# A change to a kernel

A Trainium2 kernel in raw Bass. Each change is traced through the code before it is run; then its result is given, and at the end why.

## The inputs

From the reference program:

~~~python
kernel_name = 'mk_xattn_seq_d2_seqx_r4_7a4cc7'
~~~

The reference program's inputs, by name, type and shape:

~~~text
x: float32 [2, 1024, 256]
ctx_768: float32 [2, 77, 192]
L0_xattn_wq1: float32 [256, 1024]
L0_xattn_wk1: float32 [256, 1024]
L0_xattn_wv1: float32 [256, 1024]
L0_xattn_wo1: float32 [1024, 256]
L0_xattn_bo1: float32 [256]
L0_xattn_wq2: float32 [256, 1024]
L0_xattn_wk2: float32 [192, 1024]
L0_xattn_wv2: float32 [192, 1024]
L0_xattn_wo2: float32 [1024, 256]
L0_xattn_bo2: float32 [256]
L0_xattn_w_ff1: float32 [256, 2048]
L0_xattn_b_ff1: float32 [2048]
L0_xattn_w_ff2: float32 [1024, 256]
L0_xattn_b_ff2: float32 [256]
L0_xattn_g1: float32 [256]
L0_xattn_b1: float32 [256]
L0_xattn_g2: float32 [256]
L0_xattn_b2: float32 [256]
L0_xattn_g3: float32 [256]
L0_xattn_b3: float32 [256]
L1_xattn_ln1_g: float32 [256]
L1_xattn_ln1_b: float32 [256]
L1_xattn_ln2_g: float32 [256]
L1_xattn_ln2_b: float32 [256]
L1_xattn_ln3_g: float32 [256]
L1_xattn_ln3_b: float32 [256]
L1_xattn_sa_wq: float32 [256, 1024]
L1_xattn_sa_wk: float32 [256, 1024]
L1_xattn_sa_wv: float32 [256, 1024]
L1_xattn_sa_wo: float32 [1024, 256]
L1_xattn_sa_bo: float32 [256]
L1_xattn_ca_wq: float32 [256, 1024]
L1_xattn_ca_wk: float32 [192, 1024]
L1_xattn_ca_wv: float32 [192, 1024]
L1_xattn_ca_wo: float32 [1024, 256]
L1_xattn_ca_bo: float32 [256]
L1_xattn_ff_w1: float32 [256, 2048]
L1_xattn_ff_b1: float32 [2048]
L1_xattn_ff_w2: float32 [1024, 256]
L1_xattn_ff_b2: float32 [256]
~~~

## The kernel

This version passes the check below. Parts that the changes do not touch are left out, as marked.

~~~python
import collections
from contextlib import ExitStack
import numpy as np
import concourse.bass as bass
from concourse import mybir
from concourse.alu_op_type import AluOpType as ALU
F32 = mybir.dt.float32
F16 = mybir.dt.float16
ACT = mybir.ActivationFunctionType
AX = mybir.AxisListType
P = 128
BATCH, TOKENS, DIM = 2, 1024, 256
LAYERS = 2
ROUNDS = LAYERS * BATCH
HEADS, DH = 16, 64
INNER = HEADS * DH
CTX, CTX_DIM = 77, 192
FF = 4 * DIM
EPS = 1e-5
PAIRS = HEADS // 2
TILES = TOKENS // P
KC = DIM // P
BLK = 512
BLKS = TOKENS // BLK
W_SCALE = 64.0
W_BACK = 1.0 / W_SCALE
SM_SCALE = DH ** -0.5
Q_BACK = W_BACK * SM_SCALE
VW = 2 * DH + 1
OUT_W = DH + 1
HALF = TILES // 2
KEY_STEPS = TILES // 2
PIECE = 1024
FF_CHUNKS = FF // P
PIECES = 10
GROUPS = TILES // 2
X_HEADS = HEADS // 2
X_HALF = X_HEADS * CTX
X_TILES = 5
X_ROWS = 124
# ... lines 41 to 43 left out
X_RING, X_LAG = 4, 2
X_PARTS = [(i, h) for i in range(X_TILES) for h in range(X_HEADS)
# ... lines 46 to 49 left out
CTX_COLS = 186
def x_offset(i):
    return i * X_STRIDE % CTX
def x_parts(j):
    half, i = divmod(j, X_TILES)
# ... lines 55 to 71 left out
def x_merges(n):
    if n < 3:
        return []
    block, d = divmod(n - 3, X_STEPS)
    return [(block, p) for p in x_pairs(d)]
# ... lines 77 to 83 stand in the diff
def taken(steps):
    return [s for step in steps for s in (step, take(step))]
RING, LAG = 4, 3
SHIFT_STEPS = 4, 1
POLISHED = ((1, 2, 4, 5, 6), (1, 3, 4, 5, 7))
# ... lines 89 to 95 stand in the diff
    return [Step("k", b, par, 0, ahead) for b in range(BLKS)]
def values(par, ahead):
    return [Step("v", b, par, 0, ahead) for b in range(2)]
def maxima(par, head):
    first = [Step("arrive", 0, par, 0, 0)] if head == 0 else []
    tiles = [[Step("max", (t, h), par, head, 0) for h in range(BLKS)] for t in range(TILES)]
    tiles[0] = first + tiles[0]
    for half in range(2):
        last = (half + 1) * HALF - 1
        tiles[last] = tiles[last] + [Step("combine", half, par, head, 0)]
# ... lines 106 to 112 left out
def low(s, par, head, unit):
# ... lines 114 to 119 left out
def self_unit(pair, head):
    par, last, first = pair % 2, pair == PAIRS - 1, pair == 0
    nxt, behind = (((par, 1), (1 - par, 0)), ((1 - par, 0), (1 - par, 1)))[head]
    prv = (par, 0) if head == 1 else (1 - par, 1)
    before = head == 1 or not first
    after = (1 - head) if last else 2
# ... lines 126 to 133 left out
        for at, step in zip((0, 1, 2, 4), queries(1 - par, 1) + key_blocks(1 - par, 1)):
            placed[at].append(step)
    elif not last:
        for at, step in zip((1, 3), values(1 - par, 1)):
# ... lines 138 to 164 left out
    for s in range(TILES):
# ... lines 166 to 171 left out
        spread = [peaks[1:2], peaks[2:3], peaks[3:]] if len(peaks) > 2 else [[], peaks[1:], []]
# ... lines 173 to 194 left out
    for name, part in (("q0", q[:1]), ("k0", k[:1]), ("q1 k1", q[1:] + k[1:]), ("v0", v[:1])):
# ... lines 196 to 203 left out
    par = (PAIRS - 1) % 2
# ... lines 205 to 210 left out
HIGHS = sum(ALL[k] for k in HIGH)
class Pace:
# ... lines 213 to 216 left out
    def walk(self, do, until=None):
        while self.next < len(STEPS):
            s = STEPS[self.next]
            self.next += 1
            if s.kind == "mark":
                if s.step == until:
                    return
                continue
            if s.kind == "unit":
                self.unit = s.par, s.head
                self.at, self.units = self.units // 2, self.units + 1
            do(s, self.at + s.ahead)
            self.passed[s.kind] += 1
    def here(self, *kinds):
        return sum(self.passed[k] for k in kinds)
    def n(self, *kinds, times=1):
        return (self.round * sum(ALL[k] for k in kinds) + self.here(*kinds)) * times
    def pairs(self, times=1):
# ... lines 235 to 243 left out
    def lows(self, step):
        unit = self.here("unit") - self.back(step)
        by_pool = self.polished(step)
        def mine(u, until=TILES):
# ... lines 248 to 251 left out
        return step.step in polished(self.here("unit") - self.back(step))
def build(nc, io):
    ctx = ExitStack()
    with ctx:
        def sb(name, shape, dtype=F32):
            return ctx.enter_context(nc.sbuf_tensor(name, shape, dtype))
        def ps(name, columns):
            return ctx.enter_context(nc.psum_tensor(name, [P, columns], F32))
        def sem(name):
            return ctx.enter_context(nc.semaphore(name))
# ... lines 262 to 280 left out
        ident16 = sb("ident16", [P, P], F16)
# ... lines 282 to 291 left out
        cT = [[sb(f"cT{b}{i}", [P, 2, CTX_COLS], F16) for i in range(2)] for b in range(BATCH)]
# ... lines 293 to 296 left out
        raw = [sb(f"raw_{e}", [P, PIECE]) for e in ("even", "odd")]
        wp = {kind: sb(f"wp{kind}", [P, 2, 6, P], F16) for kind in "SC"}
        m_at = 6 * PIECE
        wide = [sb(f"wide{i}", [P, m_at + M_WIDTH], F16) for i in range(2)]
        m_all = [w[:, m_at:m_at + M_WIDTH].rearrange("p (c n) -> p c n", c=KC) for w in wide]
        staged = [[sb(f"staged_{a}{i}", [P, TOKENS], F16) for i in range(2)] for a in "qk"]
        qa = [[sb(f"qa{p}{i}", [P, TOKENS], F16) for i in range(2)] for p in range(2)]
        qb = [[sb(f"qb{p}{i}", [P, TOKENS], F16) for i in range(2)] for p in range(2)]
        ka = [[sb(f"ka{p}{i}", [P, TOKENS], F16) for i in range(2)] for p in range(2)]
        kb = [[sb(f"kb{p}{i}", [P, TOKENS], F16) for i in range(2)] for p in range(2)]
        vals = [sb(f"vals{p}", [P, TILES, 2, VW], F16) for p in range(2)]
# ... lines 308 to 315 stand in the diff
        x_next = prob32[:, 2:4, :].rearrange("p s (t d) -> p (s t) d", d=DIM)
        gelu32 = prob32[:, :, 0:BLK]
        inner32 = prob32[:, :, BLK:2 * BLK]
        kd = [sb(f"kd{i}", [P, 2 * CTX], F16) for i in range(2)]
        xv = sb("xv", [P, 2 * len(X_PARTS), VW], F16)
# ... lines 321 to 337 stand in the diff
        params_loaded = sem("params_loaded")
        ctx_high = sem("ctx_high")
        ctx_split = sem("ctx_split")
        raw_loaded = [sem(f"raw_loaded_{e}") for e in ("even", "odd")]
        raw_used = [sem(f"raw_used_{e}") for e in ("even", "odd")]
        raw_scaled = [sem(f"raw_scaled_{e}") for e in ("even", "odd")]
# ... lines 344 to 380 left out
        CREDIT = 1
        held = sem("held")
        block = ctx.enter_context(nc.Block())
        def hold(eng, sem_, value):
            eng.wait_ge(sem_, value)
            eng.sem_inc(held, 1)
        @block.sync
        def _(sp):
            fetched = [0]
            def fetch(g, kind, n):
# ... lines 391 to 393 left out
                if kind == "W":
                    dest, source = raw[e][:, :], io["pieces"][l * PIECES + n, :, :]
                else:
                    dest, source = raw[e][:, 0:6 * P], io["pairs"][(2 * l + (kind == "C")) * PAIRS + n, :, :]
                if i >= 2:
                    sp.wait_ge(raw_used[e], i // 2)
                sp.dma_start(dest, source).then_inc(raw_loaded[e], 16)
            def store(g):
                sp.wait_ge(y_free, (g + 1) * (3 * TILES) + 2)
                sp.dma_start(io["out"][g % BATCH, :, :].rearrange("(t p) d -> p t d", p=P),
                             x[:, :, :]).then_inc(x_stored, 16)
            def load_next(g):
                source = io["x"] if g < BATCH else io["out"]
                sp.dma_start(x_next, source[g % BATCH, :, :].rearrange("(t p) d -> p t d", p=P))\
                  .then_inc(next_loaded, 16)
            def load_rows(l):
                sp.dma_start(rows[:, :, :], io["rows"][bass.ds(l, 1), :, :]
                             .to_broadcast([P, 3, DIM])).then_inc(rows_loaded, 16)
# ... lines 412 to 432 stand in the diff
                        if n < PAIRS:
                            fetch(g, kind, n)
                        elif g + 1 < ROUNDS:
                            fetch(g + 1, kind, n - PAIRS)
                    elif step.kind == "reload" and g:
                        sp.wait_ge(x_stored, g * 16 + CREDIT)
# ... lines 439 to 461 stand in the diff
                pace.walk(do)
            sp.sem_inc(x_stored, CREDIT)
            sp.sem_inc(a.head0_ready, CREDIT)
            sp.sem_inc(a.head1_ready, CREDIT)
            sp.sem_inc(a.row_ready, CREDIT)
            def load_first(p):
                sp.dma_start(x_next[:, 2 * p:2 * (p + 1), :],
                             io["x"][0, 2 * p * P:2 * (p + 1) * P, :].rearrange("(t p) d -> p t d", p=P))\
                  .then_inc(first_loaded[p], 16)
            load_first(0)
            load_first(1)
            fetch(0, "S", 0)
# ... lines 474 to 479 stand in the diff
            load_rows(0)
            fetch(0, "S", 1)
            fetch(0, "W", 0)
            for g in range(ROUNDS):
# ... lines 484 to 486 left out
                if g + 1 < ROUNDS:
                    hold(sp, y_full, g * (3 * TILES) + TILES + 1)
# ... lines 489 to 491 left out
                if g + 1 < ROUNDS:
                    fetch(g + 1, "S", 1)
                    fetch(g + 1, "W", 0)
                    if (g + 1) % BATCH == 0:
                        sp.wait_ge(bias_added, (g + 1) * 3 + CREDIT)
                        load_rows((g + 1) // BATCH)
            for p in range(GROUPS):
                sp.wait_ge(y_free, (ROUNDS * 3 - 1) * TILES + 2 * (p + 1) + 2)
# ... lines 500 to 502 left out
            sp.wait_ge(x_stored, (ROUNDS - 1 + GROUPS) * 16 + CREDIT)
        @block.gpsimd
        def _(pool):
            pool.memset(ident[:, :], 0.0).then_inc(consts_ready, 1)
            pool.memset(eps[:, :], EPS).then_inc(consts_ready, 1)
            pool.memset(minus_half[:, :], -0.5).then_inc(consts_ready, 1)
            pool.wait_ge(consts_ready, 3)
            pool.affine_select(out=ident[:, :], in_=ident[:, :], compare_op=ALU.not_equal, fill=1.0,
                               base=0, pattern=[[-1, P]], channel_multiplier=1).then_inc(consts_ready, 1)
            def constants():
                pool.memset(spread32, 1.0).then_inc(consts_ready, 1)
                pool.memset(mask_full, W_BACK).then_inc(consts_ready, 1)
                pool.wait_ge(consts_ready, 6)
                pool.affine_select(out=spread32, in_=spread32, compare_op=ALU.is_ge, fill=0.0,
                                   base=0, pattern=[[1, X_HALF]], channel_multiplier=-CTX).then_inc(consts_ready, 1)
                for n, (i, h) in enumerate(X_PARTS):
                    before = i * X_STRIDE - h * CTX
                    pool.affine_select(out=mask_full[:, n:n + 1], in_=mask_full[:, n:n + 1], compare_op=ALU.is_ge,
                                       fill=0.0, base=min(before, -1) if i else before, pattern=[[0, 1]],
                                       channel_multiplier=1).then_inc(consts_ready, 1)
                pool.wait_ge(consts_ready, 7 + len(X_PARTS))
                pool.tensor_copy(ident16[:, :], ident[:, :]).then_inc(consts_ready, 1)
                pool.affine_select(out=spread32, in_=spread32, compare_op=ALU.is_ge, fill=0.0,
                                   base=CTX - 1, pattern=[[-1, X_HALF]], channel_multiplier=CTX)\
                    .then_inc(consts_ready, 1)
                for n, (i, h) in enumerate(X_PARTS):
                    pool.affine_select(out=mask[:, n:n + 1], in_=mask_full[:, n:n + 1], compare_op=ALU.is_ge,
                                       fill=0.0, base=(h + 1) * CTX - 1 - i * X_STRIDE, pattern=[[0, 1]],
# ... lines 531 to 537 stand in the diff
                e = i % 2
                hold(pool, raw_loaded[e], (i // 2 + 1) * 16)
# ... lines 540 to 554 stand in the diff
            def split_piece(n):
                at = n % 8
                high, low = [w[:, at * PIECE:(at + 1) * PIECE] for w in wide]
                split(lambda e: raw[e][:, :], high, low, piece_split)
            def norm(index, p):
                two = slice(2 * p, 2 * p + 2)
                pool.wait_ge(moments_ready, index * TILES + 2 * (p + 1))
                pool.tensor_tensor(var_eps[:, two], mean_var[:, two, 1], eps[:, :], ALU.add)\
                    .then_inc(var_ready, 1)
                pool.wait_ge(var_ready, index * GROUPS + (p + 1))
                pool.tensor_tensor(rstd[:, two], var_eps[:, two], minus_half[:, :], ALU.pow)\
                    .then_inc(rstd_ready, 1)
# ... lines 567 to 575 left out
            def attention(g):
                pace = Pace(g)
                def do(step, pair):
# ... lines 579 to 591 left out
                    elif step.kind == "polish":
                        slot = pace.slot(step)
                        pool.wait_ge(a.exp_done, pace.tiles(step) + SCORE_RING)
                        pool.tensor_tensor(prob[1][:, slot, :], prob32[:, slot, :],
                                           prob[0][:, slot, :], ALU.subtract).then_inc(a.polished, 1)
                pace.walk(do)
            def cross(g):
                def polish(n):
                    slot = n % X_RING
                    pool.wait_ge(xexp_done, g * X_ALL + n + 1)
                    pool.tensor_tensor(prob[1][0:X_ROWS, slot, :], prob32[0:X_ROWS, slot, :],
                                       prob[0][0:X_ROWS, slot, :], ALU.subtract).then_inc(xpolished, 1)
                for n in range(X_ALL):
                    if x_by_pool(n):
                        polish(n)
                    if n == 1:
                        add_bias(g * 3 + 1, 1)
                    elif n == 3:
                        hold(pool, y_full, g * (3 * TILES) + TILES)
                        split_piece(8)
# ... lines 612 to 623 stand in the diff
                for p in range(GROUPS):
                    norm(g * 3 + 1, p)
                cross(g)
                for p in range(GROUPS):
                    norm(g * 3 + 2, p)
                add_bias(g * 3 + 2, 2)
                if g + 1 < ROUNDS:
                    for p in range(GROUPS):
                        norm(g * 3 + 3, p)
# ... lines 633 to 636 left out
        def _(pe):
            pe.sem_inc(a.scores_full, CREDIT)
# ... lines 639 to 643 left out
            def attention(g):
                pace = Pace(g)
                b = g % BATCH
                def bank():
                    n = pace.here(*HIGH)
                    if n >= len(first_high):
                        pe.wait_ge(a.work_free, pace.n(*HIGH) + HIGH_RING)
                    elif n >= 4:
                        pe.wait_ge(a.work_free, pace.n(*HIGH) - 3 + HIGH_RING)
# ... lines 653 to 655 left out
                def next_peak():
                    pe.wait_ge(a.peak_free, pace.n(*PEAK) + 1)
                    return self_peaks[pace.here(*PEAK) % PEAK_RING]
                def weight(kind, c, column):
                    return [wp[kind][:, part, column + (c if column == 0 else 2 * c), :] for part in range(2)]
                def do(step, pair):
# ... lines 662 to 695 left out
                    elif step.kind == "cv":
                        out = bank()
                        for k, i in enumerate(sorted({i for i, h in X_PARTS if h // 2 == pair % HALF})):
                            cols = slice(x_offset(i), x_offset(i) + X_ROWS)
                            for c in range(2):
                                last = three(out[0:X_ROWS, k * P:(k + 1) * P],
                                             [cT[b][part][:, c, cols] for part in range(2)],
                                             weight("C", c, 3), c == 0, c == 1)
                        last.then_inc(a.work_full, 1)
                    elif step.kind == "arrive":
                        pe.wait_ge(a.head0_ready, pace.n("arrive", times=8 * MOVES) + (8 * MOVES + CREDIT))
                    elif step.kind == "max":
                        if head == 1 and s == (0, 0):
# ... lines 709 to 722 stand in the diff
                        elif pace.here("score") == 1 and g:
                            pe.wait_ge(y_free, g * (3 * TILES) + 2)
                        pe.wait_ge(a.exp_done, pace.n("score") + 1)
                        out = scores[pace.here("score") % SCORE_RING]
                        q = slice(s // KEY_STEPS * BLK, (s // KEY_STEPS + 1) * BLK)
                        parts = [(slice(k * P, (k + 1) * P), slice(i * BLK, (i + 1) * BLK))
                                 for i in range(2) for k in (2 * (s % KEY_STEPS) + i,)]
                        for keys, at in parts:
                            pe.matmul(out[:, at], ka[par][head][:, keys], qa[par][head][:, q],
                                      start=True, stop=False)
                        if s % KEY_STEPS == 0:
                            pe.wait_ge(a.row_ready, pace.shifts(step) * 16 + CREDIT)
# ... lines 735 to 739 left out
                    elif step.kind == "value":
                        slot = pace.here("value") % RING
                        pe.wait_ge(a.polished if pace.polished(step) else a.refined, pace.lows(step))
                        first = s % KEY_STEPS == 0
# ... lines 744 to 790 left out
            def cross(g, walk):
# ... lines 792 to 815 left out
                def shift(block_):
# ... lines 817 to 825 left out
                def score(n, beside):
# ... lines 827 to 834 left out
                    for i in range(2):
                        half, tile = divmod(2 * d + i, X_TILES)
# ... lines 837 to 846 left out
                    for i in range(2):
                        half, tile = divmod(2 * d + i, X_TILES)
# ... lines 849 to 888 left out
                first, second = (g + 1) * HIGHS - 1 + HIGH_RING, (g + 1) * HIGHS + HIGH_RING
# ... lines 890 to 943 left out
            def feed_forward(g, ahead):
# ... lines 945 to 975 left out
                for t in range(TILES):
                    if t == 0:
                        pe.wait_ge(inner_ready, base + BLKS * FF_CHUNKS + 1)
                    if t % HALF == 0:
                        pe.wait_ge(inner_low, base + (t // HALF + 1) * FF_CHUNKS)
                    beside = {}
                    if ahead and t in (4, 5):
                        names = [f"max{2 * (t - 4) + i}{end}" for i in range(2) for end in (" first", "")]
                        beside = {c: (lambda name=name: ahead(name)) for c, name in zip((0, 2, 4, 6), names)}
                    project(index, t, 6, beside=beside)
                    if ahead:
                        for name in marks.get(t, []):
                            ahead(name)
            pe.wait_ge(consts_ready, 4)
# ... lines 990 to 998 stand in the diff
                cross(g, walk)
                walk = attention(g + 1) if g + 1 < ROUNDS else None
                feed_forward(g, walk)
        @block.scalar
        def _(act):
            act.sem_inc(a.exp_done, SCORE_RING)
            def attention(g):
# ... lines 1006 to 1009 left out
                def do(step, pair):
                    par, head, s = step.par, step.head, step.step
                    if step.kind == "start":
                        act.wait_ge(a.head0_ready, pace.pairs(8 * MOVES) + CREDIT)
                        act.wait_ge(a.head1_ready, pace.pairs(8 * MOVES) + CREDIT)
# ... lines 1015 to 1019 left out
                    elif step.kind == "v":
                        out = bank()
                        if s == 0 and pace.here("v") >= 4:
                            act.wait_ge(a.probs_used, pace.n("v", times=TILES) + (RING - 2 * TILES))
                        act.activation(vals[par][:, 4 * s:4 * (s + 1), :, DH:2 * DH],
                                       out[:, :].rearrange("p (t h d) -> p t h d", h=2, d=DH),
                                       ACT.Copy, scale=W_BACK).then_inc(a.work_high, 1)
# ... lines 1027 to 1030 left out
                    elif step.kind == "ck":
                        out = bank()
                        for h in range(2):
                            mine = slice(h * DH, (h + 1) * DH)
# ... lines 1035 to 1042 left out
                    elif step.kind == "cv":
                        out = bank()
                        mine = [(n, i, h) for n, (i, h) in enumerate(X_PARTS) if h // 2 == pair % HALF]
                        for n, i, h in mine:
                            at = (i - mine[0][1]) * P + h % 2 * DH
                            last = act.activation(xv[0:X_ROWS, pair // HALF * len(X_PARTS) + n, DH:2 * DH],
                                                  out[0:X_ROWS, at:at + DH], ACT.Identity,
                                                  scale=mask[0:X_ROWS, n:n + 1])
                        last.then_inc(a.work_high, 1)
                    elif step.kind == "score":
                        n = pace.here("score")
                        source = scores[n % SCORE_RING][:, :]
# ... lines 1055 to 1060 left out
            def norm(index, p, chunks=range(KC)):
                k, l = index % 3, index // (3 * BATCH)
                if 0 in chunks:
                    act.wait_ge(turned_full, index * GROUPS + (p + 1))
                    if index or p >= 2:
                        act.wait_ge(norm_split, index * GROUPS + (p - 1))
                for c in chunks:
                    source = turn_bank(index, p)[:, 2 * c * P:2 * (c + 1) * P]
                    gain = params[:, l, 2 * k * KC + c:2 * k * KC + c + 1]
                    bias = params[:, l, (2 * k + 1) * KC + c:(2 * k + 1) * KC + c + 1]
                    act.activation(hT[0][:, c, 2 * p * P:2 * (p + 1) * P], source, ACT.Identity,
                                   bias=bias, scale=gain)
                    last = act.activation(t32[:, p % 2, c, :], source, ACT.Identity,
                                          bias=bias, scale=gain)
                if KC - 1 in chunks:
                    last.then_inc(turned_out, 1)
            def cross(g):
# ... lines 1078 to 1083 left out
                def exponential(n):
                    act.wait_ge(xscores_full, g * X_ALL + n + 1)
                    if n >= X_RING:
                        heads, steps = x_used(n - X_RING)
# ... lines 1088 to 1091 left out
                    source = scores[n % 2][0:X_ROWS, :]
# ... lines 1093 to 1100 left out
            def feed_forward(g, ahead):
                index, l = g * 3 + 2, g // BATCH
                base = g * (BLKS * FF_CHUNKS)
                def high(n):
                    s, m = divmod(n, FF_CHUNKS)
                    act.wait_ge(inner_ready, base + (n + 3))
                    act.activation(oT[0][:, m, s * BLK:(s + 1) * BLK], inner32[:, n % 2, :], ACT.Copy,
                                   scale=W_BACK).then_inc(inner_high, 1)
                for n in range(BLKS * FF_CHUNKS):
# ... lines 1110 to 1119 left out
                    if ahead and 8 <= n < 12:
                        norm(index + 1, (n - 8) // 2, [n % 2])
                    elif ahead and n == 13:
                        ahead("q0")
                    elif ahead and n == 14:
                        ahead("k0")
                high(BLKS * FF_CHUNKS - 1)
                if ahead:
                    norm(index + 1, 2)
                    norm(index + 1, 3)
# ... lines 1130 to 1149 stand in the diff
                for p in range(GROUPS):
                    norm(g * 3 + 1, p)
                cross(g)
                for p in range(2):
                    norm(g * 3 + 2, p)
                walk = attention(g + 1) if g + 1 < ROUNDS else None
# ... lines 1156 to 1169 stand in the diff
            dve.sem_inc(a.work_free, HIGH_RING)
            dve.sem_inc(a.outs_free, 1)
            def attention(g):
                pace = Pace(g)
                def next_peak():
                    dve.wait_ge(a.peak_full, pace.n(*PEAK) + 1)
                    return self_peaks[pace.here(*PEAK) % PEAK_RING]
                def do(step, pair):
# ... lines 1178 to 1185 left out
                    if kind in ("q", "k"):
                        parts = staged["qk".index(kind)]
                        cols = slice(s * BLK, (s + 1) * BLK)
                        dve.scalar_tensor_tensor(out=parts[1][:, cols], in0=out[:, :],
                                                 scalar=Q_BACK if kind == "q" else W_BACK,
                                                 in1=parts[0][:, cols], op0=ALU.mult, op1=ALU.subtract)\
                           .then_inc(a.work_free, 1)
                    elif kind == "v":
                        v = vals[par][:, :, :, :].rearrange("p t h w -> p (t h) w")[:, 8 * s:8 * (s + 1), :]
                        dve.scalar_tensor_tensor(out=v[:, :, 0:DH],
                                                 in0=out[:, :].rearrange("p (n d) -> p n d", d=DH),
                                                 scalar=W_BACK, in1=v[:, :, DH:2 * DH],
                                                 op0=ALU.mult, op1=ALU.subtract).then_inc(a.work_free, 1)
                    elif kind == "merge":
                        upper, lower = [oT[i][:, pair, s * BLK:(s + 1) * BLK] for i in range(2)]
                        dve.tensor_tensor(lower, out[:, :], upper, ALU.subtract).then_inc(a.work_free, 1)
                    elif kind == "ck":
                        for h in range(2):
                            mine, cols = slice(h * DH, (h + 1) * DH), slice(h * CTX, (h + 1) * CTX)
                            last = dve.scalar_tensor_tensor(out=kd[1][mine, cols], in0=out[mine, 0:CTX],
                                                            scalar=W_BACK, in1=kd[0][mine, cols],
                                                            op0=ALU.mult, op1=ALU.subtract)
                        last.then_inc(a.work_free, 1)
                    elif kind == "cm":
                        upper, lower = [m[:, :, pair * 2 * CTX:(pair + 1) * 2 * CTX] for m in m_all]
                        dve.scalar_tensor_tensor(out=lower,
                                                 in0=out[:, 0:4 * CTX].rearrange("p (c n) -> p c n", c=KC),
                                                 scalar=W_BACK, in1=upper, op0=ALU.mult, op1=ALU.subtract)\
                           .then_inc(a.work_free, 1)
                    elif kind == "cv":
                        mine = [(n, i, h) for n, (i, h) in enumerate(X_PARTS) if h // 2 == pair % HALF]
                        for n, i, h in mine:
                            at = (i - mine[0][1]) * P + h % 2 * DH
                            v = xv[0:X_ROWS, pair // HALF * len(X_PARTS) + n, :]
                            last = dve.scalar_tensor_tensor(out=v[:, 0:DH], in0=out[0:X_ROWS, at:at + DH],
                                                            scalar=mask[0:X_ROWS, n:n + 1], in1=v[:, DH:2 * DH],
                                                            op0=ALU.mult, op1=ALU.subtract)
                        last.then_inc(a.work_free, 1)
                    elif step.kind == "max":
                        out = next_peak()
                        t, h = s
                        if s == (0, 0) and pace.here("combine"):
                            dve.wait_ge(a.shift_combined, pace.n("combine"))
                        dve.tensor_reduce(minima[:, t, h:h + 1], out[:, :], AX.X, ALU.max, negate=True)\
# ... lines 1230 to 1243 stand in the diff
                        dve.tensor_tensor(prob[1][:, slot, :], prob32[:, slot, :],
                                          prob[0][:, slot, :], ALU.subtract).then_inc(a.refined, 1)
                    elif step.kind == "gather":
                        dve.wait_ge(a.probs_used, pace.n("value") + RING)
                        view = self_outs[:, 0:HALF * OUT_W].rearrange("p (t w) -> p t w", w=OUT_W)
                        inverse = inv[:, s * HALF:(s + 1) * HALF]
                        dve.reciprocal(inverse, view[:, :, DH]).then_inc(a.inverse_ready, 1)
                        dve.wait_ge(a.inverse_ready, pace.n("gather") + 1)
                        dve.tensor_tensor(o_nat[:, par, s * HALF:(s + 1) * HALF, head * DH:(head + 1) * DH],
                                          view[:, :, 0:DH], inverse.unsqueeze(2).to_broadcast([P, HALF, DH]),
                                          ALU.mult).then_inc(a.outs_free, 1)
                return lambda until=None: pace.walk(do, until)
            def moments(index, p):
                source = x if index % 3 else x_next
                for t in (2 * p, 2 * p + 1):
                    dve.bn_stats(stats[:, t, :], source[:, t, :]).then_inc(centred, 1)
# ... lines 1260 to 1262 left out
            def normalise(index, p):
                source = x if index % 3 else x_next
                dve.wait_ge(rstd_ready, index * GROUPS + (p + 1))
                if index or p >= 2:
                    dve.wait_ge(turned_full, index * GROUPS + (p - 1))
                for t in (2 * p, 2 * p + 1):
                    dve.tensor_scalar(xn[:, t % 4, :], source[:, t, :], mean_var[:, t, 0:1], rstd[:, t:t + 1],
                                      ALU.subtract, ALU.mult).then_inc(norm_ready, 1)
            def split(index, p):
                dve.wait_ge(turned_out, index * GROUPS + (p + 1))
# ... lines 1273 to 1282 left out
            def cross(g, walk):
# ... lines 1284 to 1293 left out
                def shift(block_):
# ... lines 1295 to 1396 left out
            def feed_forward(g, ahead):
# ... lines 1398 to 1402 left out
                def low(n):
# ... lines 1404 to 1409 left out
                for n in range(BLKS * FF_CHUNKS):
# ... lines 1411 to 1414 left out
                    dve.scalar_tensor_tensor(out=inner32[:, n % 2, :], in0=four[2 * ((n + 1) % 2)],
                                             scalar=bias_a[:, m:m + 1], in1=gelu32[:, n % 2, :],
                                             op0=ALU.add, op1=ALU.mult).then_inc(inner_ready, 1)
# ... lines 1418 to 1435 left out
                dve.wait_ge(bias_added, index + (1 + CREDIT))
# ... lines 1437 to 1444 left out
                        for name in marks.get(t, []):
                            ahead(name)
            for p in range(GROUPS):
                hold(dve, first_loaded[p], 16)
# ... lines 1449 to 1475 stand in the diff
                feed_forward(g, walk)
def kernel(**inputs):
    import concourse.bacc as bacc
    from concourse.bass_utils import run_bass_kernel_spmd
    def both(a, b):
        return np.stack([np.asarray(inputs[f"L0_xattn_{a}"]), np.asarray(inputs[f"L1_xattn_{b}"])])
    turned = np.asarray(inputs["ctx_768"]).transpose(0, 2, 1)[:, :, np.arange(CTX_COLS) % CTX]
    padded = np.zeros((BATCH, 2 * P, CTX_COLS), turned.dtype)
# ... lines 1484 to 1505 left out
        pairs.append(np.concatenate([q, np.stack([k, v], axis=4).reshape(*k.shape[:3], 4, P)], axis=3))
# ... lines 1507 to 1514 left out
    for name, a in arrays.items():
        feed[f"in_{name}"] = np.ascontiguousarray(a)
        io[name] = nc.dram_tensor(f"in_{name}", a.shape, mybir.dt.from_np(a.dtype), kind="ExternalInput").ap()
    io["out"] = nc.dram_tensor("out_x", (BATCH, TOKENS, DIM), F32, kind="ExternalOutput").ap()
# ... lines 1519 to 1521 left out
~~~

## The check

Each version is built for the chip and then run in the instruction-level simulator with its race detector on. The run must end, and the outputs must be finite and agree with the reference within bounds. A version can fail by a data race, a semaphore race, a deadlock, NaN or inf, wrong values, a read of memory that it has not written, or a refusal by the build. The simulator fills memory that was never written with NaN and refuses most reads of bytes that still belong to an earlier tile.

## Change 1, to the kernel above

~~~diff
--- before.py
+++ after.py
@@ -77,7 +77,7 @@
 X_MERGES = [(b, p) for b in range(BLKS) for p in range(PAIRS)]
 X_LATER = [(HALF + t, g) for t in range(HALF) for g in range(len(PEAK_GROUPS))]
 Step = collections.namedtuple("Step", "kind step par head ahead")
-PEAK = ("max", "shift")
+PEAK = ("max",)
 HIGH = ("q", "k", "v", "merge", "ck", "cm", "cv")
 def take(step):
     return Step("take", (step.kind, step.step), step.par, step.head, step.ahead)
@@ -89,7 +89,6 @@
 FIRST_POLISHED = (0, 1, 2, 3, 4, 5, 6)
 SCORE_RING, PEAK_RING, HIGH_RING = 2, 2, 1
 MOVES = 12
-SHIFT_W = 72
 def queries(par, ahead):
     return [Step("q", b, par, 0, ahead) for b in range(BLKS)]
 def key_blocks(par, ahead):
@@ -308,8 +307,7 @@
         prob32 = sb("prob32", [P, 4, TOKENS])
         prob = [sb(f"prob{i}", [P, 4, TOKENS], F16) for i in range(2)]
         minima = sb("minima", [P, TILES, 2])
-        shift16 = [sb("shift16", [P, SHIFT_W], F16)]
-        shift_rows = sb("shift_rows", [HALF, P], F16)
+        shift16 = [sb(f"shift16{i}", [P, HALF], F16) for i in range(2)]
         inv = sb("inv", [P, TILES])
         o_nat = sb("o_nat", [P, 2, TILES, P])
         oT = [sb(f"oT{i}", [P, PAIRS, TOKENS], F16) for i in range(2)]
@@ -321,17 +319,24 @@
         mask = sb("mask", [P, len(X_PARTS)])
         spread_rows = sb("spread_rows", [P, X_HALF], F16)
         x_shift = sb("x_shift", [P, TILES, HEADS], F16)
-        shift16.append(x_shift[:, :, :].rearrange("p t h -> p (t h)")[:, 0:SHIFT_W])
         x_rows = qa[0]
         spread32 = prob32[:, 0, 0:X_HALF]
         mask_full = prob32[:, 1, 0:len(X_PARTS)]
         c32 = o_nat[:, :, :, :].rearrange("p a b c -> p (a b c)")[:, 0:BATCH * 2 * CTX_COLS]
+        def moves(which, par, head):
+            mine, others = [slice(r, r + DH) for r in (head * DH, (1 - head) * DH)]
+            up, low = [part[mine, :] for part in staged["qk".index(which)]]
+            qa_, qb_, ka_, kb_ = [t[par][head] for t in (qa, qb, ka, kb)]
+            if which == "q":
+                return [(qa_[mine, :], up), (qa_[others, :], up), (qb_[mine, :], low)]
+            return [(ka_[mine, :], up), (ka_[others, :], low), (kb_[mine, :], up)]
         def o_part(s, t):
             return o_nat[:, s % 2, (s // 2 % 2) * HALF + t, :]
         consts_ready = sem("consts_ready")
         ones_ready = sem("ones_ready")
         x_loaded = sem("x_loaded")
         first_loaded = [sem(f"first_loaded{p}") for p in range(GROUPS)]
+        first_weights = sem("first_weights")
         next_loaded = sem("next_loaded")
         rows_loaded = sem("rows_loaded")
         ctx_loaded = sem("ctx_loaded")
@@ -412,21 +417,16 @@
             def attention(g):
                 pace = Pace(g)
                 source = io["x"] if g < BATCH else io["out"]
-                def staged_ready(step):
+                def spread(which, step):
                     hold(sp, a.work_free, pace.n("take") + 1 + HIGH_RING)
                     if step.ahead:
                         sp.wait_ge(a.scores_full, pace.pairs(2 * TILES) + (CREDIT - 4 * TILES))
-                def spread(which, step, heads=(0, 1)):
-                    for head in heads:
-                        mine, others = [slice(r, r + DH) for r in (head * DH, (1 - head) * DH)]
-                        up, low = [part[mine, :] for part in staged["qk".index(which)]]
-                        qa_, qb_, ka_, kb_ = [t[step.par][head] for t in (qa, qb, ka, kb)]
-                        if which == "q":
-                            moves = [(qa_[mine, :], up), (qa_[others, :], up), (qb_[mine, :], low)]
-                        else:
-                            moves = [(ka_[mine, :], up), (ka_[others, :], low), (kb_[mine, :], up)]
-                        for dest, source in moves:
+                    for head in range(2 if step.ahead else 1):
+                        for dest, source in moves(which, step.par, head):
                             sp.dma_start(dest, source).then_inc((a.head0_ready, a.head1_ready)[head], 16)
+                    if which == "k" and not step.ahead:
+                        for dest, source in moves("q", step.par, 1):
+                            sp.dma_start(dest, source).then_inc(a.head1_ready, 16)
                 def do(step, pair):
                     if step.kind == "fetch":
                         kind, n = step.step
@@ -439,23 +439,16 @@
                         sp.dma_start(x[:, :, :], source[g % BATCH, :, :].rearrange("(t p) d -> p t d", p=P))\
                           .then_inc(x_loaded, 16)
                     elif step.kind == "take" and step.step == ("q", BLKS - 1):
-                        staged_ready(step)
-                        spread("q", step, (0, 1) if step.ahead else (0,))
+                        spread("q", step)
                     elif step.kind == "take" and step.step == ("k", BLKS - 1):
-                        staged_ready(step)
-                        if step.ahead:
-                            spread("k", step)
-                        else:
-                            spread("k", step, (0,))
-                            spread("q", step, (1,))
-                            spread("k", step, (1,))
+                        spread("k", step)
                     elif step.kind == "shift":
-                        sp.wait_ge(a.peak_free, pace.n(*PEAK) + 1 + PEAK_RING)
+                        sp.wait_ge(a.shift_combined, pace.n("shift") + 1)
                         row = DH if step.head == 0 else 0
                         cols = slice(step.step * BLK, (step.step + 1) * BLK)
                         sp.dma_start(qb[step.par][step.head][row:row + 1, cols]
-                                     .rearrange("o (t c) -> o t c", t=HALF),
-                                     shift_rows[:, :]).then_inc(a.row_ready, 16)
+                                     .rearrange("o (p t) -> o p t", t=HALF),
+                                     shift16[step.step][:, :]).then_inc(a.row_ready, 16)
                 pace.walk(do, "shift")
                 if g:
                     store(g - 1)
@@ -474,6 +467,7 @@
             sp.dma_start(params[:, :, :], io["params"].rearrange("l p n -> p l n")).then_inc(params_loaded, 16)
             load_first(2)
             load_first(3)
+            hold(sp, first_loaded[2], 16)
             fetch(0, "C", 0)
             sp.dma_start(c32, io["ctx"][:, :]).then_inc(ctx_loaded, 16)
             sp.dma_start(x[:, :, :], io["x"][0, :, :].rearrange("(t p) d -> p t d", p=P)).then_inc(x_loaded, 16)
@@ -531,7 +525,27 @@
                                        channel_multiplier=-1).then_inc(consts_ready, 1)
                 pool.wait_ge(consts_ready, 9 + 2 * len(X_PARTS))
                 pool.tensor_copy(spread_rows[:, :], spread32).then_inc(consts_ready, 1)
-            splits = [0]
+            def second_rows():
+                pool.drain()
+                pool.memset(kb[1][0][DH:DH + 1, :], 1.0)
+                pool.drain()
+                pool.memset(kb[1][1][0:DH, :], 1.0)
+                pool.memset(qb[1][1][0:DH, :], 0.0)
+                pool.drain()
+                pool.memset(vals[1][:, :, :, 2 * DH:VW], 1.0)
+                pool.memset(kd[1][:, :], 0.0)
+            def mask_rows():
+                for half in range(2):
+                    pool.tensor_scalar(xv[:, half * len(X_PARTS):(half + 1) * len(X_PARTS), 2 * DH], mask[:, :],
+                                       W_SCALE, 1.0, ALU.mult, ALU.mult)
+                pool.drain().then_inc(ones_ready, 1)
+            def context_low():
+                hold(pool, ctx_high, 2 * BATCH)
+                for b in range(BATCH):
+                    high, low = [t[:, :, :].rearrange("p c n -> p (c n)") for t in cT[b]]
+                    last = pool.tensor_tensor(low, c32[:, 2 * b * CTX_COLS:2 * (b + 1) * CTX_COLS], high, ALU.subtract)
+                last.then_inc(ctx_split, 1)
+            splits = [1]
             def split(source, high, low, done):
                 i = splits[0]
                 splits[0] += 1
@@ -540,15 +554,9 @@
                 pool.tensor_scalar(high, source(e), W_SCALE, 1.0, ALU.mult, ALU.mult)
                 pool.tensor_scalar(source(e), source(e), W_SCALE, 1.0, ALU.mult, ALU.mult)\
                     .then_inc(raw_scaled[e], 1)
-                pool.wait_ge(raw_scaled[e], i // 2 + 1)
+                pool.wait_ge(raw_scaled[e], i // 2 + (1 if e else 0))
                 pool.tensor_tensor(low, source(e), high, ALU.subtract).then_inc(raw_used[e], 1)
                 pool.drain().then_inc(done, 1)
-            def split_first():
-                high, low = [wp["S"][:, part, :, :].rearrange("p s n -> p (s n)") for part in range(2)]
-                splits[0] += 1
-                pool.wait_ge(raw_scaled[0], 1)
-                pool.tensor_tensor(low, raw[0][:, 0:6 * P], high, ALU.subtract).then_inc(raw_used[0], 1)
-                pool.drain().then_inc(self_split, 1)
             def split_pair(kind):
                 high, low = [wp[kind][:, part, :, :].rearrange("p s n -> p (s n)") for part in range(2)]
                 split(lambda e: raw[e][:, 0:6 * P], high, low, self_split if kind == "S" else cross_split)
@@ -612,12 +620,12 @@
                     elif n == 6:
                         split_piece(9)
             pool.sem_inc(bias_added, CREDIT)
-            norm(0, 0)
-            norm(0, 1)
-            split_first()
-            norm(0, 2)
-            norm(0, 3)
+            second_rows()
+            for p in range(GROUPS):
+                norm(0, p)
             constants()
+            mask_rows()
+            context_low()
             split_pair("C")
             for g in range(ROUNDS):
                 attention(g)
@@ -709,14 +717,10 @@
                             pe.wait_ge(a.head1_ready, pace.n("arrive", times=8 * MOVES) + CREDIT)
                         out = next_peak()
                         t, h = s
-                        pe.matmul(out[:, :], qa[par][head][:, t * P:(t + 1) * P],
+                        first_query = t // HALF * BLK + t % HALF
+                        pe.matmul(out[:, :], qa[par][head][:, first_query:first_query + (P - 1) * HALF + 1:HALF],
                                   ka[par][head][:, h * BLK:(h + 1) * BLK], start=True, stop=True)\
                             .then_inc(a.peak_full, 1)
-                    elif step.kind == "shift":
-                        out = next_peak()
-                        pe.wait_ge(a.shift_combined, pace.n("shift") + 1)
-                        pe.transpose(out[0:SHIFT_W, 0:P // 2].bitcast(F16), shift16[s][:, :], ident16[:, :])\
-                          .then_inc(a.peak_full, 1)
                     elif step.kind == "score":
                         if pace.here("score") == 0:
                             pe.wait_ge(a.work_free, g * HIGHS + len(first_high) + HIGH_RING)
@@ -990,9 +994,8 @@
             for p in range(GROUPS):
                 turn(0, p)
             walk = attention(0)
-            walk("max3")
+            walk("shift")
             pe.wait_ge(consts_ready, 10 + 2 * len(X_PARTS))
-            walk("shift")
             pe.wait_ge(ones_ready, 2)
             hold(pe, ctx_split, 1)
             for g in range(ROUNDS):
@@ -1130,20 +1133,24 @@
             act.wait_ge(consts_ready, 3)
             act.activation(inv[:, 0:2], eps[:, :], ACT.Exp)
             hold(act, raw_loaded[0], 16)
-            first = raw[0][:, 0:6 * P]
-            act.activation(wp["S"][:, 0, :, :].rearrange("p s n -> p (s n)"), first, ACT.Copy, scale=W_SCALE)
-            act.activation(first, first, ACT.Copy, scale=W_SCALE).then_inc(raw_scaled[0], 1)
+            act.activation(wp["S"][:, 0, :, :].rearrange("p s n -> p (s n)"), raw[0][:, 0:6 * P],
+                           ACT.Copy, scale=W_SCALE).then_inc(first_weights, 1)
             act.wait_ge(params_loaded, 16)
             for p in range(GROUPS):
                 norm(0, p)
             walk = attention(0)
-            walk("v1")
-            act.wait_ge(consts_ready, 10 + 2 * len(X_PARTS))
+            walk("k0")
             hold(act, ctx_loaded, 16)
             for b in range(BATCH):
                 for part in range(2):
                     cols = slice((2 * b + part) * CTX_COLS, (2 * b + part + 1) * CTX_COLS)
                     act.activation(cT[b][0][:, part, :], c32[:, cols], ACT.Copy).then_inc(ctx_high, 1)
+            walk("q1 k1")
+            act.wait_ge(a.work_free, 4 + HIGH_RING)
+            for dest, source in moves("k", 0, 1):
+                act.dma_start(dest, source).then_inc(a.head1_ready, 16)
+            walk("v1")
+            act.wait_ge(consts_ready, 10 + 2 * len(X_PARTS))
             hold(act, ctx_split, 1)
             for g in range(ROUNDS):
                 walk()
@@ -1156,14 +1163,12 @@
                 feed_forward(g, walk)
         @block.vector
         def _(dve):
-            def own_rows(p):
-                dve.memset(kb[p][0][DH:DH + 1, :], 1.0)
-                dve.memset(kb[p][1][0:DH, :], 1.0)
-                dve.memset(qb[p][1][0:DH, :], 0.0)
-                dve.memset(vals[p][:, :, :, 2 * DH:VW], 1.0)
-                dve.memset(kd[p][:, :], 0.0)
-                dve.memset(shift16[p][:, :], 0.0)
-            own_rows(0)
+            dve.memset(kb[0][0][DH:DH + 1, :], 1.0)
+            dve.memset(kb[0][1][0:DH, :], 1.0)
+            dve.memset(qb[0][1][0:DH, :], 0.0)
+            dve.memset(vals[0][:, :, :, 2 * DH:VW], 1.0)
+            dve.memset(kd[0][:, :], 0.0)
+            dve.drain().then_inc(ones_ready, 1)
             dve.sem_inc(y_free, 2)
             dve.sem_inc(inner_ready, 2)
             dve.sem_inc(a.peak_free, PEAK_RING)
@@ -1230,14 +1235,10 @@
                            .then_inc(a.peak_free, 1)
                     elif step.kind == "combine":
                         dve.wait_ge(a.peak_free, pace.n(*PEAK) + PEAK_RING)
-                        dve.tensor_reduce(shift16[s][:, 0:HALF], minima[:, s * HALF:(s + 1) * HALF, :],
+                        dve.wait_ge(a.row_ready, pace.n("combine", times=16) + CREDIT)
+                        dve.tensor_reduce(shift16[s][:, :], minima[:, s * HALF:(s + 1) * HALF, :],
                                           AX.X, ALU.min)\
                            .then_inc(a.shift_combined, 1)
-                    elif step.kind == "shift":
-                        out = next_peak()
-                        dve.wait_ge(a.row_ready, pace.n("shift", times=16) + CREDIT)
-                        dve.tensor_copy(shift_rows[:, :], out[0:HALF, 0:P // 2].bitcast(F16))\
-                           .then_inc(a.peak_free, 1)
                     elif step.kind == "refine":
                         slot = pace.slot(step)
                         dve.wait_ge(a.exp_done, pace.tiles(step) + SCORE_RING)
@@ -1449,27 +1450,21 @@
                 moments(0, p)
                 if p:
                     normalise(0, p - 1)
+                if p == 1:
+                    dve.wait_ge(first_weights, 1)
+                    high, low = [wp["S"][:, part, :, :].rearrange("p s n -> p (s n)") for part in range(2)]
+                    dve.scalar_tensor_tensor(out=low, in0=raw[0][:, 0:6 * P], scalar=W_SCALE, in1=high,
+                                             op0=ALU.mult, op1=ALU.subtract).then_inc(raw_used[0], 1)
+                    dve.drain().then_inc(self_split, 1)
                 if p >= 2:
                     split(0, p - 2)
             normalise(0, GROUPS - 1)
             split(0, GROUPS - 2)
             split(0, GROUPS - 1)
-            own_rows(1)
-            dve.drain().then_inc(ones_ready, 1)
             hold(dve, params_loaded, 16)
             walk = attention(0)
             walk("shift")
             dve.wait_ge(consts_ready, 10 + 2 * len(X_PARTS))
-            hold(dve, ctx_high, 2 * BATCH)
-            for b in range(BATCH):
-                high, low = [t[:, :, :].rearrange("p c n -> p (c n)") for t in cT[b]]
-                last = dve.tensor_tensor(low, c32[:, 2 * b * CTX_COLS:2 * (b + 1) * CTX_COLS], high, ALU.subtract)
-            last.then_inc(ctx_split, 1)
-            for half in range(2):
-                dve.tensor_scalar(xv[:, half * len(X_PARTS):(half + 1) * len(X_PARTS), 2 * DH], mask[:, :],
-                                  W_SCALE, None, ALU.mult)
-            dve.drain().then_inc(ones_ready, 1)
-            dve.wait_ge(ones_ready, 2)
             for g in range(ROUNDS):
                 cross(g, walk)
                 walk = attention(g + 1) if g + 1 < ROUNDS else None
~~~

### Trace

1. Hunks in order.
   - `PEAK` loses "shift" and `SHIFT_W` goes.
   - `shift16` becomes two [P, 4] fp16 tiles; `shift_rows` and the alias on `x_shift` go.
   - `moves` becomes a shared function; `first_weights` is new.
   - SP: q moves for head 1 issue in the k step and the first head-1 k moves leave; the shift DMA reads `shift16` directly; a hold on `first_loaded[2]` is added.
   - Pool: gains `second_rows`, `mask_rows`, `context_low`; `splits` starts at 1; the `raw_scaled` target changes; `split_first` goes.
   - PE: max uses strided queries, no shift transpose, consts wait after `walk("shift")`.
   - ACT: only the high part of S0, an earlier context cast, and three DMAs of its own.
   - DVE: fewer memsets, an early `ones_ready`, the S0 low part, a `row_ready` wait in combine, and the context and mask work gone.

2. Query mapping. `first_query = t // HALF * BLK + t % HALF`, step 4. Tile 0 reads 0,4,...,508. Tile 3 reads 3..511 (end 512). Tile 7 starts at 515 and ends at 1024 exclusive, inside qa. Each slice has 128 columns. Partition p of `minima[:, t]` holds query half*512 + 4p + t%4. The DMA destination `"o (p t) -> o p t"` with t=4 puts `shift16[p, t]` at column 4p+t. The orders agree. The sizes are 128*4 = 512 on both sides, the destination stays on one partition, and the source's partitions are its dim 0. The strided qa is the stationary operand with dim 0 intact, so it is legal.

3. Is all of `shift16` written? The combine writes [P, 4] from `minima` [P, 4, 2], the whole tile, so the removed zero memset is not needed. The padding columns existed only for the transpose. `x_shift` lost a memset of 72 columns, but the old fill did not cover its 128 columns, so the cross code could not depend on it for full coverage. Its writers are left out.

4. Peak ring. The waits are `peak_free >= n+1` on PE and `peak_full >= n+1` on DVE. With 2 credits, PE's use n needs n-1 releases, which is the release of use n-2. PE, DVE and the combine (`n(*PEAK) + PEAK_RING`) all count max alone, and no step increments for shift any more. The combine still waits for its last reduce, which settles DVE's own read after write.

5. `shift16` reuse. The combine waits `row_ready >= 16n + 1`, with n earlier combines. Combine 0 waits for 1 (the SP credit), combine 1 for 17, combine 2 for 33. SP's shift n waits `shift_combined >= n+1`. So each shift DMA lands fully before the next combine, only one is in flight, and the counts cannot mix. DVE's write also cannot overtake the DMA's read.

6. Can that wait deadlock? Combine 1 needs shift 0 already issued. If SP blocked at `store(g-1)` before shift 0 while DVE reached combine 1 inside feed_forward, both would stall. The old PE code took `walk("max3")`, then the consts wait that covers `ident16`, then `walk("shift")`. That fits shift 0 lying before the mark, just after combine 0 at tile 3. SP walks to the same mark before `store`. `SHIFT_STEPS = 4, 1` fits combine 0, shift 0 (step 4), combine 1 (tile 7), shift 1 (step 1), next combine 0 (tile 3). The placement lines are left out, so this is strong but not proven.

7. qb row overwrite. The shift DMA used to pass through PE's transpose. Now max matmuls on PE feed the minima, `peak_free`, combine and SP. PE's earlier score matmuls on that parity's qb precede those max matmuls, and matmuls complete in order. The old reads are therefore finished.

8. S0 split. ACT writes the high part and increments `first_weights`. DVE waits 1, computes raw*64 - high, and increments `raw_used[0]`, then `self_split` by drain. SP's S1 fetch (i=2) waits `raw_used[0] >= 1`; ACT's read of raw precedes it through `first_weights`. Pool: i=1 is C0, e=1, `raw_scaled[1]` wait 0+1 = 1, its own first increment. i=2, e=0, wait 1+0 = 1, again its own first, since ACT no longer increments. i=3 waits 2, i=4 waits 2. All correct. `raw_loaded[0]` for i=2 is 32, also right.

9. Could Pool's S1 split increment `self_split` before DVE's drain? It must overwrite `wp["S"]` after PE has used it, and PE uses it only after `self_split`. The guarding lines are left out.

10. Head arrivals. head0: SP q (3) + SP k (3) = 96 + credit. head1: SP q (3) + ACT k (3) = 96 + credit. PE waits for 97 on each, the full counts. Pair 1 increments come later: ACT's "start" waits both at 97 before staged is rewritten. Total `MOVES` is still 12.

11. ACT's DMAs. Are both halves of staged k ready? `work_free >= 4 + HIGH_RING` = 5 means one credit plus q0, k0, q1, k1 by DVE. ACT's own high writes precede DVE's reads of them through `work_high`. ACT has walked "q1 k1" before waiting, so DVE can get there. The dtype is fp16 to fp16, plain copies, allowed from ACT. The destination ka/kb[0][1] has no earlier reader. DVE's `kb[0][1][0:DH]` memset touches rows 0:64, while the kb move takes rows 64:128.

12. `second_rows` on Pool writes parity 1 rows and `kd[1]`. Readers on PE come after `ones_ready >= 2`, which needs DVE's drain and Pool's drain. The first shift DMA on row 0 of `qb[1][1]` follows PE progress past that wait. DVE's own ck write into `kd[1]` depends on PE's `work_full` after it. The two increments come from two engines, but only their sum is visible as a wait, so no swap can satisfy it early. Memset starts at partitions 0 and 64 are fine.

13. `mask_rows` reads `mask` after Pool's `consts_ready, 9 + 2*len` wait: 4+2+1+len+2+len = 9+2len, so every mask write is counted. DVE and ACT write other columns of xv (0:128), and column 128 is Pool's.

14. `context_low`. c32 aliases `o_nat`. Can DVE's gather overwrite c32 while Pool reads it, now that DVE itself no longer waits? Gather waits `probs_used` from PE, which does no value work before `hold(pe, ctx_split, 1)`. `ctx_high` reaches 4 from ACT's four casts, after `ctx_loaded`. Shapes are 372 columns on all three operands. One increment covers both subtracts: each Q7 is strict FIFO, and the increment needs all eight done.

15. Startup cycle check. ACT stops at `ctx_loaded` after k0; that DMA needs only the `first_loaded[2]` hold. Pool needs `moments_ready`, then `ctx_high`. PE's max steps need head0, hence SP and DVE. DVE's `first_weights` needs ACT, which needs `consts_ready` 3 from Pool's first memsets. No loop closes. Pool's spread32 and mask_full sit in prob32 slots 0 and 1, separate from x_next in slots 2 and 3; ACT's exponentials start after its consts wait.

16. Weighing. No printed line gives a fault. The riskiest new access is the combine's overwrite of `shift16` read by a DMA, closed by `dve.wait_ge(a.row_ready, pace.n("combine", times=16) + CREDIT)`. The residual risk is a deadlock through the unseen step order, or a hidden wait. The forecast is that the version should pass.

Verdict before the run: it passes the check (chance of passing: 77 in 100).

### Result

The version deadlocked.

~~~text
DeadlockException: Deadlock detected!
simulate(): machine quiescent with 37 timeline(s) still parked — deadlock:
  core 0 I-10377: parked on SemWait { wait: SyncWait { sync_type: semaphore, id: 135, ant_name: Some("self_peak_free"), wait_mode: sem_ge_imm, wait_value: Some(269), wait_reg: None }, receive_overhead_ns: 29 }
  core 0 I-1662: parked on SemWait { wait: SyncWait { sync_type: semaphore, id: 140, ant_name: Some("self_exp_done"), wait_mode: sem_ge_imm, wait_value: Some(131), wait_reg: None }, receive_overhead_ns: 35 }
[cut]
~~~

## Trying a fix

The printed waits fit a round 1 that cannot begin its exponentials. `self_peak_free` 269 is PE's `n + 1` for n = 268, thus 256 maxima of round 0 and 12 of round 1. `self_exp_done` 131 is `SCORE_RING` plus 129 exponentials, likely Pool's first polish of round 1. The message is cut, so the parked ACT wait is not shown. STEPS is walked in every round with pair 0 at `ahead` 0. There SP's new `spread` leaves out head 1's k moves, and ACT's replacement with `a.head1_ready` stands in the startup only. Round 0 brings 8 * 96 + 1 = 769. Round 1's pair 0 brings 48, so 817, against 865. ACT's "start" likely parks there, DVE and PE behind it. A repair must supply these three moves in every later round; SP's `spread` already waits for both staged halves, and round 0 can keep ACT's.

~~~diff
--- before.py
+++ after.py
@@ -426,5 +426,5 @@
                             sp.dma_start(dest, source).then_inc((a.head0_ready, a.head1_ready)[head], 16)
                     if which == "k" and not step.ahead:
-                        for dest, source in moves("q", step.par, 1):
+                        for dest, source in moves("q", step.par, 1) + (moves("k", step.par, 1) if g else []):
                             sp.dma_start(dest, source).then_inc(a.head1_ready, 16)
                 def do(step, pair):
~~~

In rounds 1 to 3 SP again issues three q and three k moves for head 1 of pair 0, so `a.head1_ready` gains 96 per pair and reaches 865. Round 0 keeps ACT's three, with no double count. The destinations and the wait before them are those of the passing kernel. The remaining risk is a race or a stall in the later rounds that the deadlock hid, such as the direct read of `shift16`; the printed waits seem to cover it. Chance of passing: 88 in 100.

The patched version passed the check.

The run confirms that the missing head-1 moves were the deadlock and that nothing behind it fails the check; it does not show which wait ACT or DVE stood at, and the patched version was not run on a chip. PE's wait is the printed one: in round 1 DVE's combine waits for 266, 274 and so on in steps of 8, never for 269. The body of `pairs` is left out, so ACT's 865 is read from its use; PE's printed `a.head1_ready` wait at head 1's first maximum gives 9 * 96 + 1 = 865 as well. The patch cures the fault and adds no wait. Round 0 keeps ACT's three DMAs, while rounds 1 to 3 leave all six to SP, as before the change.

## Why change 1 failed

The rule comes from the code: every pair owes `8 * MOVES` = 96 per head, because `Pace.walk` replays the same `STEPS` in each round and the waits count pairs across rounds. Before the change, `spread("k", step, (1,))` stood inside the walk and paid head 1's last three moves in every round. A chip would hang too, because no instruction ever supplies the 48.

The trace in hindsight. Step 10 went wrong. It counted "head1: SP q (3) + ACT k (3) = 96 + credit" for the first pair and concluded "Total `MOVES` is still 12" for all. It assumed that `not step.ahead` means the start of the program, as step 1 did in writing that "the first head-1 k moves leave". The printed code shows otherwise: `walk` runs over the global `STEPS` for each `Pace(g)`, ACT's feed-forward calls `ahead("q0")` and `ahead("k0")` for the next round, and the three ACT DMAs stand before `for g in range(ROUNDS):`. A count at g = 1 would have shown it.

Step 15 looked for a cycle only at startup, though this stall is a missing increment in round 1. Step 6 kept its deadlock doubt on the shift order, and the patched version has the same shift order and the same combine wait, so that was not the fault. Step 16's "No printed line gives a fault" is false.

To carry over. When a DMA or increment moves from a step replayed every round into a prologue, on the same engine or another, recount its semaphore in round 1 as well as round 0, and check that the condition that drops it (`not step.ahead` here) holds only in the round that the prologue covers.
